# A change to a kernel

A Trainium2 kernel in Tile for eight cores. Each change is traced through the code before it is run; then its result is given, and at the end why.

## The inputs

From the reference program:

~~~python
kernel_name = 'mk_seq_preln_d1_jaxref_r8_4f601a'
_drawn_inputs = setup_float32
def setup_float32(seed: int=0):
    np.random.seed(seed)
    _w = jnp.asarray
    def _L0_attn_setup():
        import jax, jax.numpy as jnp
        import numpy as np
        DIM = 128
        B, T = (4, 512)
        CAP = 10.0
        EPS_N = 1e-06
        EPS_RMS = 1e-08
        def softcap(x, a=CAP):
            return a * jnp.tanh(x / a)
        key = jax.random.key(0)
        k1, k2 = jax.random.split(key)
        x = jax.random.normal(k1, (B, T, DIM), dtype=jnp.float32)
        W = jax.random.normal(k2, (DIM, 4 * DIM), dtype=jnp.float32) / np.sqrt(DIM)
        b = jnp.zeros((4 * DIM,), dtype=jnp.float32)
        input_bias = -jnp.ones((DIM,), dtype=jnp.float32)
        scale = jnp.ones((DIM,), dtype=jnp.float32)
        return {'x': x, 'W': W, 'b': b, 'input_bias': input_bias, 'scale': scale}
    _L0_attn_in = _L0_attn_setup()
    def _L0_ffn_setup():
        import jax, jax.numpy as jnp
        import numpy as np
        B, S, D, H, E, K, F = (1, 128, 128, 16, 8, 2, 512)
        def layernorm(x, g, b, eps=1e-05):
            m = x.mean(-1, keepdims=True)
            v = ((x - m) ** 2).mean(-1, keepdims=True)
            return (x - m) * jax.lax.rsqrt(v + eps) * g + b
        key = jax.random.key(0)
        ks = jax.random.split(key, 8)
        n = lambda k, shape, sc: jax.random.normal(k, shape, dtype=jnp.float32) * sc
        return {'x': n(ks[0], (B, S, D), 1.0), 'w_qkv': n(ks[1], (D, 3 * D), D ** (-0.5)), 'w_o': n(ks[2], (D, D), D ** (-0.5)), 'g1': jnp.ones((D,), jnp.float32), 'b1': jnp.zeros((D,), jnp.float32), 'wg': n(ks[3], (D, E), D ** (-0.5)), 'w1': n(ks[4], (E, D, F), D ** (-0.5)), 'bb1': jnp.zeros((E, F), jnp.float32), 'w2': n(ks[5], (E, F, D), F ** (-0.5)), 'bb2': jnp.zeros((E, D), jnp.float32), 'g2': jnp.ones((D,), jnp.float32), 'b2': jnp.zeros((D,), jnp.float32)}
    _L0_ffn_in = _L0_ffn_setup()
    _d = {'L0_attn_x': _L0_attn_in['x'], 'L0_attn_W': _L0_attn_in['W'], 'L0_attn_b': _L0_attn_in['b'], 'L0_attn_input_bias': _L0_attn_in['input_bias'], 'L0_attn_scale': _L0_attn_in['scale'], 'L0_ffn_w_qkv': _L0_ffn_in['w_qkv'], 'L0_ffn_w_o': _L0_ffn_in['w_o'], 'L0_ffn_g1': _L0_ffn_in['g1'], 'L0_ffn_b1': _L0_ffn_in['b1'], 'L0_ffn_wg': _L0_ffn_in['wg'], 'L0_ffn_w1': _L0_ffn_in['w1'], 'L0_ffn_bb1': _L0_ffn_in['bb1'], 'L0_ffn_w2': _L0_ffn_in['w2'], 'L0_ffn_bb2': _L0_ffn_in['bb2'], 'L0_ffn_g2': _L0_ffn_in['g2'], 'L0_ffn_b2': _L0_ffn_in['b2']}
    _x0 = _d['L0_attn_x']
    _d['L0_attn_x'] = jax.random.normal(jax.random.fold_in(jax.random.key(0), 1), (32, 256, 128), dtype=_x0.dtype)
    del _x0
    return _d
def setup_float32(seed=0):
    import zlib
    import numpy as np
    out = dict(_drawn_inputs(seed))
    spreads = {'L0_attn_b': (0.0, 0.1),
     'L0_attn_input_bias': (-1.0, 0.6),
     'L0_attn_scale': (1.0, 0.2),
     'L0_ffn_g1': (1.0, 0.2),
     'L0_ffn_b1': (0.0, 0.1),
     'L0_ffn_bb1': (0.0, 0.427),
     'L0_ffn_bb2': (0.0, 0.301),
     'L0_ffn_g2': (1.0, 0.2),
     'L0_ffn_b2': (0.0, 0.1)}
    factors = {}
    for name, (base, spread) in spreads.items():
        noise = np.random.default_rng([zlib.crc32(name.encode()), seed]).standard_normal(out[name].shape)
        drawn = base * np.exp(spread * noise) if base else spread * noise
        out[name] = jnp.asarray(drawn.astype(out[name].dtype))
    for name, factor in factors.items():
        out[name] = (out[name] * factor).astype(out[name].dtype)
    return out
def setup_inputs():
    return {k: jnp.asarray(v).astype(jnp.bfloat16) for k, v in setup_float32(0).items()}
~~~

## The kernel

This version passes the check below.

~~~python
import contextlib
from concourse import bass, mybir
from concourse.libnrt import PhysicalAddress, get_dma_mask_from_physical, logical_to_physical_core_id
from concourse.masks import make_identity
BF = mybir.dt.bfloat16
F32 = mybir.dt.float32
I32 = mybir.dt.int32
U32 = mybir.dt.uint32
ACT = mybir.ActivationFunctionType
OP = mybir.AluOpType
AX = mybir.AxisListType
LO, HI = 1e-30, 1e30
def input_shard_spec():
    return {"L0_attn_x": (("core_a", "core_b", "hbm"), None, None)}
def kernel(tc, ins, outs):
    nc = tc.nc
    x_d = ins["L0_attn_x"]
    out_d = outs[0]
    NB, S, D, E = 4, 256, 128, 8
    V, G, A, P, SY = nc.vector, nc.gpsimd, nc.scalar, nc.tensor, nc.sync
    def after(later, earlier):
        tc.add_manual_dep(later.ins, earlier.ins.name,
                          mybir.DependencyInfo(mybir.DependencyClass.NoSync, mybir.DependencyReason.DATA), reason="table order")
    es = contextlib.ExitStack()
    with es:
        cst = es.enter_context(tc.sbuf_pool(name="cst", bufs=1))
        wk = es.enter_context(tc.sbuf_pool(name="wk", bufs=2))
        per = es.enter_context(tc.sbuf_pool(name="per", bufs=1))
        front = es.enter_context(contextlib.ExitStack())
        front.enter_context(tc.block(name="front", schedule_with_timeline_sim=True))
        load_a = A.preload_act_table_set("natural_log_exp_and_others")
        x_n = per.tile([128, 8, D], BF, name="x_n")
        SY.dma_start(out=x_n[:, 0:2], in_=x_d[0].rearrange("(t p) d -> p t d", p=128))
        SY.dma_start(out=x_n[:, 2:4], in_=x_d[1].rearrange("(t p) d -> p t d", p=128))
        W = cst.tile([128, 512], BF, name="W")
        SY.dma_start(out=W[:], in_=ins["L0_attn_W"][:, :])
        SY.dma_start(out=x_n[:, 4:8], in_=x_d[2:4].rearrange("b (t p) d -> p (b t) d", p=128))
        rA = cst.tile([32, 128], BF, name="rA")
        G.memset(rA[:], 0.0)
        rB = cst.tile([64, 128], BF, name="rB")
        SY.dma_start(out=rA[1:5, :], in_=ins["L0_attn_b"][:].rearrange("(g d) -> g d", d=128))
        SY.dma_start(out=rA[0:1, :], in_=ins["L0_attn_input_bias"][:].unsqueeze(0))
        G.memset(rB[:], 0.0)
        SY.dma_start(out=rB[0:1, :], in_=ins["L0_attn_scale"][:].unsqueeze(0))
        SY.dma_start(out=rB[1:2, :], in_=ins["L0_ffn_g1"][:].unsqueeze(0))
        SY.dma_start(out=rB[2:3, :], in_=ins["L0_ffn_b1"][:].unsqueeze(0))
        SY.dma_start(out=rB[32:64, :], in_=ins["L0_ffn_bb1"][:, :].rearrange("e (c p) -> (e c) p", p=128))
        x_sb = per.tile([128, 8, D], BF, name="x_sb")
        SY.dma_start(out=x_sb[:].rearrange("p (b t) d -> p b (t d)", t=2), in_=x_d[:].rearrange("b (p t) d -> p b (t d)", t=2))
        wqkv = cst.tile([128, 384], BF, name="wqkv")
        SY.dma_start(out=wqkv[:], in_=ins["L0_ffn_w_qkv"][:, :])
        wo = cst.tile([128, 128], BF, name="wo")
        SY.dma_start(out=wo[:], in_=ins["L0_ffn_w_o"][:, :])
        wg = cst.tile([128, E], BF, name="wg")
        SY.dma_start(out=wg[:], in_=ins["L0_ffn_wg"][:, :])
        w1 = cst.tile([128, E, 512], BF, name="w1")
        w2 = cst.tile([128, E, 4, 128], BF, name="w2")
        for q in range(2):
            SY.dma_start(out=w1[:, 4 * q:4 * q + 4], in_=ins["L0_ffn_w1"][4 * q:4 * q + 4].rearrange("e d f -> d e f"))
            SY.dma_start(out=w2[:, 4 * q:4 * q + 4], in_=ins["L0_ffn_w2"][4 * q:4 * q + 4].rearrange("e (c f) d -> f e c d", f=128))
        bb2 = cst.tile([E, 128], BF, name="bb2")
        SY.dma_start(out=bb2[:], in_=ins["L0_ffn_bb2"][:, :])
        g2 = cst.tile([128, 128], BF, name="g2")
        SY.dma_start(out=g2[:], in_=ins["L0_ffn_g2"][:].partition_broadcast(128))
        b2 = cst.tile([128, 128], BF, name="b2")
        SY.dma_start(out=b2[:], in_=ins["L0_ffn_b2"][:].partition_broadcast(128))
        ident = cst.tile([128, 128], BF, name="ident")
        make_identity(nc, ident[:])
        mhalf = cst.tile([128, 8], F32, name="mhalf")
        G.memset(mhalf[:], -0.5)
        ebase = cst.tile([128, 4], F32, name="ebase")
        G.memset(ebase[:], 2.718281828459045)
        iota8 = cst.tile([128, E], I32, name="iota8")
        G.iota(iota8[:], pattern=[[1, E]], base=0, channel_multiplier=0)
        io8 = cst.tile([128, E], F32, name="io8")
        G.tensor_copy(out=io8[:], in_=iota8[:])
        ones1 = cst.tile([128, 1], BF, name="ones1")
        V.memset(ones1[:], 1.0)
        eps5 = cst.tile([128, 1], F32, name="eps5")
        V.memset(eps5[:], 1e-5)
        eps8 = cst.tile([128, 1], F32, name="eps8")
        V.memset(eps8[:], 1e-8)
        v9 = per.tile([128, 8, 16, 9], BF, name="v9")
        G.memset(v9[:], 1.0)
        hs = cst.tile([128, 2, 4], F32, name="hs")
        hm = cst.tile([128, 2, 4, 256], BF, name="hm")
        x1 = per.tile([128, 8, D], F32, name="x1")
        xn2 = per.tile([128, 8, D], BF, name="xn2")
        hT = per.tile([128, NB * S], BF, name="hT")
        wgt = per.tile([128, 8, E], F32, name="wgt")
        oN = per.tile([128, 8, D], BF, name="oN")
        acc = per.tile([128, 8, D], F32, name="acc")
        pcB = cst.tile([128, 64], F32, name="pcB")
        gb = cst.tile([128, 4], F32, name="gb")
        dscale = cst.tile([128, 128], BF, name="dscale")
        rd_all = per.tile([128, NB, 2, 16], F32, name="rd_all")
        GRP = ((0, 2), (2, 1), (3, 1))
        mine = [per.tile([128, 2 * n, D], BF, name="mine%d" % i) for i, (_, n) in enumerate(GRP)]
        every = [per.tile([128, 7, n, 2 * D], BF, name="every%d" % i) for i, (_, n) in enumerate(GRP)]
        ps = es.enter_context(tc.psum_pool(name="ps", bufs=2))
        ps1 = es.enter_context(tc.psum_pool(name="ps1", bufs=1))
        ex_i = []
        ylast, hook, tail, fresh = {}, {}, [False, None], {0, 1, 2, 3}
        h1_last, front_done = [None], []
        gates, lnx, last_g = [], [], [None]
        def v_(i):
            if tail[0]:
                if tail[1] is not None:
                    after(i, tail[1])
                tail[1] = i
            return i
        def stats(src, nm, aft=None):
            n = len(src)
            st = wk.tile([128, n, 6], F32, name=nm + "st")
            mv = wk.tile([128, n, 2], F32, name=nm + "mv")
            for t in range(n):
                i = v_(V.bn_stats(out=st[:, t], in_=src[t]))
                if aft is not None:
                    after(i, aft)
            for t in range(n):
                v_(V.bn_aggr(out=mv[:, t], in_=st[:, t]))
            return mv
        def rstd_pool(mv, nm):
            n = mv.shape[1]
            rs = wk.tile([128, n], F32, name=nm + "rs")
            ve = wk.tile([128, n], F32, name=nm + "ve")
            G.tensor_scalar(out=ve[:], in0=mv[:, :, 1], scalar1=1e-5, scalar2=1.0, op0=OP.add, op1=OP.mult)
            G.tensor_tensor(out=rs[:], in0=ve[:], in1=mhalf[:, 0:n], op=OP.pow)
            return rs
        def pow_act(src, power, eps, nm, scale=1.0, shape=(128, 2)):
            l = wk.tile(list(shape), F32, name=nm + "l")
            o = wk.tile(list(shape), F32, name=nm + "o")
            if eps is None:
                i = A.activation(out=l[:], in_=src, func=ACT.Ln, scale=scale)
            else:
                i = A.activation(out=l[:], in_=src, func=ACT.Ln, scale=scale, bias=eps[:, 0:1])
            j = A.activation(out=o[:], in_=l[:], func=ACT.Exp, scale=power)
            lnx.append((i, j))
            return o
        def col(ap, i):
            return ap[:, bass.ds(i, 1)].rearrange("p a d -> p (a d)")
        def unperm(ap):
            return ap.rearrange("d (t p) -> d p t", t=2)
        def tok(ap, t):
            return ap.rearrange("d (p t) -> d p t", t=2)[:, :, t]
        sg, h_v = {}, {}
        def ln1(b, mv, rs):
            xn = wk.tile([128, 2, D], BF, name="xn")
            for t in range(2):
                V.tensor_scalar(out=xn[:, t], in0=x_n[:, 2 * b + t], scalar1=mv[:, t, 0:1], scalar2=rs[:, t:t + 1], op0=OP.subtract, op1=OP.mult)
            xp = ps.tile([128, 256], BF, name="xp", tag="pa")
            for t in range(2):
                P.transpose(out=xp[:, t * 128:(t + 1) * 128], in_=xn[:, t], identity=ident[:])
            xnT = wk.tile([128, 256], BF, name="xnT")
            ev = V.tensor_copy(out=xnT[:], in_=xp[:])
            gA = ps.tile([128, 2, 256], F32, name="gA", tag="sc")
            gB = ps1.tile([128, 2, 256], F32, name="gB", tag=("nd", "pb")[b % 2])
            gp = {0: gA[:, 0], 1: gA[:, 1], 3: gB[:, 0], 2: gB[:, 1]}
            for g in (0, 1, 3, 2):
                P.matmul(gp[g], lhsT=W[:, g * 128:(g + 1) * 128], rhs=xnT[:], start=True, stop=True)
            r = []
            for g, s in ((0, 0.1), (1, 0.5), (3, 1.0), (2, 0.5)):
                o = wk.tile([128, 256], F32, name="g%d" % g, bufs=4)
                gates.append(A.activation(out=o[:], in_=gp[g], func=ACT.Tanh, scale=s, bias=gb[:, g:g + 1]))
                r.append(o)
                if g == 0:
                    Ei = wk.tile([128, 256], F32, name="Ei", bufs=4)
                    gates.append(A.activation(out=Ei[:], in_=o[:], func=ACT.Exp, scale=10.0))
                    r.append(Ei)
                elif g == 1:
                    F = wk.tile([128, 256], F32, name="F", bufs=4)
                    V.tensor_scalar(out=F[:], in0=o[:], scalar1=-0.5, scalar2=0.5, op0=OP.mult, op1=OP.add)
                    r.append(F)
            sg[b] = r
            return ev
        km_all = per.tile([128, NB, 4, 256], BF, name="km_all")
        qm_all = per.tile([128, NB, 4, 256], BF, name="qm_all")
        xT_all = per.tile([128, NB, 256], BF, name="xT_all")
        def pre_s(b):
            ti, Ei, tf, F, tz, to = sg[b]
            ET = wk.tile([128, 256], F32, name="ET", bufs=4)
            G.tensor_tensor(out=ET[:], in0=Ei[:], in1=tz[:], op=OP.mult)
            Mx = wk.tile([128, 256], F32, name="Mx")
            Nn = wk.tile([128, 256], F32, name="Nn", bufs=4)
            Cc = wk.tile([128, 256], F32, name="Cc")
            Co = wk.tile([128, 256], F32, name="Co", bufs=4)
            i0 = V.tensor_tensor_scan(out=Mx[:], data0=F[:], data1=Ei[:], initial=1.0, op0=OP.mult, op1=OP.max)
            i1 = V.tensor_tensor_scan(out=Nn[:], data0=F[:], data1=Ei[:], initial=0.0, op0=OP.mult, op1=OP.add)
            V.scalar_tensor_tensor(out=Nn[:], in0=Mx[:], scalar=1e-6, in1=Nn[:], op0=OP.mult, op1=OP.add)
            i2 = V.tensor_tensor_scan(out=Cc[:], data0=F[:], data1=ET[:], initial=0.0, op0=OP.mult, op1=OP.add)
            if b > 0:
                for i in (i0, i1, i2):
                    after(i, gate_v[min(b, 2)])
                og = wk.tile([128, 256], F32, name="og")
                A.activation(out=og[:], in_=to[:], func=ACT.Copy, scale=0.5, bias=0.5)
                G.tensor_tensor(out=Co[:], in0=og[:], in1=Cc[:], op=OP.mult)
                sg[b] += [Nn, Co]
                return
            V.scalar_tensor_tensor(out=Co[:], in0=to[:], scalar=1.0, in1=Cc[:], op0=OP.add, op1=OP.mult)
            rec = wk.tile([128, 256], F32, name="rec0", bufs=1)
            h = wk.tile([128, 256], BF, name="h")
            for q in range(2):
                z = slice(q * 128, (q + 1) * 128)
                V.reciprocal(out=rec[:, z], in_=Nn[:, z])
            for q in range(2):
                z = slice(q * 128, (q + 1) * 128)
                gate_v[1] = V.scalar_tensor_tensor(out=h[:, z], in0=Co[:, z], scalar=0.5, in1=rec[:, z], op0=OP.mult, op1=OP.mult)
            sg[b].append(h)
        gate_v = {}
        def pre_h(b):
            if b == 0:
                h = sg[b][-1]
            else:
                Nn, Co = sg[b][-2:]
                h = wk.tile([128, 256], BF, name="h")
                rec = pow_act(Nn[:], -1.0, None, "rn", shape=(128, 256))
                V.tensor_tensor(out=h[:], in0=Co[:], in1=rec[:], op=OP.mult)
            yield
            sq = wk.tile([128, 256], BF, name="sq")
            if b == 1:
                A.activation(out=sq[:], in_=h[:], func=ACT.Square)
            else:
                V.tensor_tensor(out=sq[:], in0=h[:], in1=h[:], op=OP.mult)
            hp = ps1.tile([128, 2, 136], F32, name="hp", tag="pb")
            for t in range(2):
                P.matmul(hp[:, t, 0:128], lhsT=tok(h[:], t), rhs=dscale[:], start=True, stop=True)
            for t in range(2):
                P.matmul(hp[:, t, 128:129], lhsT=tok(sq[:], t), rhs=ones1[:], start=True, stop=True)
            yield
            rinv = pow_act(hp[:, :, 128], -0.5, eps8, "ri", scale=1.0 / 128)
            for t in range(2):
                V.scalar_tensor_tensor(out=x1[:, 2 * b + t], in0=hp[:, t, 0:128], scalar=rinv[:, t:t + 1], in1=x_sb[:, 2 * b + t], op0=OP.mult, op1=OP.add)
        def pre_b(b):
            mv = stats([x1[:, 2 * b + t] for t in range(2)], "l2")
            rs = pow_act(mv[:, :, 1], -0.5, eps5, "l2r")
            for t in range(2):
                V.tensor_scalar(out=xn2[:, 2 * b + t], in0=x1[:, 2 * b + t], scalar1=mv[:, t, 0:1], scalar2=rs[:, t:t + 1], op0=OP.subtract, op1=OP.mult)
            yield
            xp2 = ps.tile([128, 256], BF, name="xp2", tag="pa")
            for t in range(2):
                P.transpose(out=xp2[:, t * 128:(t + 1) * 128], in_=xn2[:, 2 * b + t], identity=ident[:])
            xn2T = xT_all[:, b]
            V.tensor_copy(out=xn2T.rearrange("d (p t) -> d p t", t=2), in_=unperm(xp2[:]))
            qp = ps.tile([128, 256], F32, name="qp", tag="pa")
            kp = ps.tile([128, 256], F32, name="kp", tag="pa")
            for g, o in enumerate((qp, kp)):
                P.matmul(o[:], lhsT=wqkv[:, g * 128:(g + 1) * 128], rhs=xn2T, start=True, stop=True)
            vp = (ps1 if b == 0 else ps).tile([128, 2, 128], F32, name="vp", tag="nd" if b == 0 else "pa")
            for t in range(2):
                P.matmul(vp[:, t], lhsT=xn2T[:, t * 128:(t + 1) * 128], rhs=wqkv[:, 256:384], start=True, stop=True)
            qT = wk.tile([128, 256], BF, name="qT")
            V.tensor_copy(out=qT[:], in_=qp[:])
            for z in range(2):
                m = slice(2 * z, 2 * z + 2)
                i = V.tensor_tensor(out=qm_all[:, b, m], in0=hm[:, 0, m], in1=qT[:].unsqueeze(1).to_broadcast([128, 2, 256]), op=OP.mult)
            vo, vi = v9[:, 2 * b:2 * b + 2, :, 0:8], vp[:].rearrange("p t (h i) -> p t h i", i=8)
            if b == 0:
                gate_v[2] = i
                for j in range(4):
                    A.activation(out=km_all[:, b, j], in_=kp[:], func=ACT.Copy, scale=hs[:, 1, j:j + 1])
                    if j == 0:
                        A.activation(out=vo, in_=vi, func=ACT.Copy)
            else:
                kT = wk.tile([128, 256], BF, name="kT")
                A.activation(out=kT[:], in_=kp[:], func=ACT.Copy)
                V.tensor_tensor(out=km_all[:, b], in0=hm[:, 1], in1=kT[:].unsqueeze(1).to_broadcast([128, 4, 256]), op=OP.mult)
                yield
                V.tensor_copy(out=vo, in_=vi)
            yield
        def norm_o(o, rd, nd):
            V.reciprocal(out=rd, in_=nd[:, :, :, 8])
            V.tensor_tensor(out=o.rearrange("p t (h i) -> p t h i", i=8), in0=nd[:, :, :, 0:8],
                            in1=rd.unsqueeze(3).to_broadcast([128, 2, 16, 8]), op=OP.mult)
        def av(b, nd, hd, first, blocks):
            for lhsT, kt, qt in blocks:
                P.matmul(nd[:, qt, hd], lhsT=lhsT, rhs=v9[:, 2 * b + kt, hd], start=first, stop=False, skip_group_check=True)
                first = False
        def attn(b):
            qv, km = qm_all[:, b].rearrange("p m (t q) -> p t m q", t=2), km_all[:, b]
            nd = ps1.tile([128, 2, 16, 9], F32, name="nd")
            prev = None
            for u in range(9):
                if u < 8:
                    j, m = u // 2, 2 * (u % 2)
                    sc = ps.tile([128, 8, 128], F32, name="sc", tag="sc")
                    P.matmul(sc[:, 0:4], lhsT=km[:, j, 0:128], rhs=qv[:, :, m:m + 2], start=True, stop=True)
                    P.matmul(sc[:, 4:6], lhsT=km[:, j, 128:256], rhs=qv[:, 1, m:m + 2], start=True, stop=True)
                    pr = wk.tile([128, 3, 2, 128], BF, name="pr", bufs=6)
                    A.activation(out=pr[:], in_=sc[:, 0:6].rearrange("p (c h) q -> p c h q", h=2), func=ACT.Exp, scale=8 ** -0.5)
                    dv = pr[:, 0:3:2]
                    G.affine_select(out=dv, in_=dv, pattern=[[0, 2], [0, 2], [1, 128]], compare_op=OP.is_ge, fill=0.0, base=0, channel_multiplier=-1)
                    yield
                if u > 0:
                    for j in range(2):
                        av(b, nd, 2 * u - 2 + j, u == 1 and j == 0, ((prev[:, 0, j], 0, 0), (prev[:, 1, j], 0, 1), (prev[:, 2, j], 1, 1)))
                prev = pr
            norm_o(oN[:, 2 * b:2 * b + 2], rd_all[:, b], nd)
            yield
        def attn_exact(b):
            with tc.For_i(0, 4, 1) as m:
                nd = ps1.tile([128, 2, 4, 9], F32, name="nd")
                qx = wk.tile([128, 256], BF, name="qx", bufs=1)
                V.tensor_copy(out=qx[:].unsqueeze(1), in_=qm_all[:].rearrange("p b m q -> p (b m) q")[:, bass.ds(4 * b + m, 1)])
                kx = wk.tile([128, 4, 256], BF, name="kx", bufs=1)
                V.tensor_copy(out=kx[:].unsqueeze(1), in_=km_all[:, bass.ds(b, 1)])
                vx = wk.tile([128, 2, 4, 9], BF, name="vx", bufs=1)
                for j in range(4):
                    V.tensor_copy(out=vx[:, :, j], in_=v9[:, bass.ds(2 * b, 2)].rearrange("p t h i -> p t (h i)")[:, :, bass.ds(36 * j + 9 * m, 9)])
                for j in range(4):
                    for qt in range(2):
                        n = 128 * (qt + 1)
                        sc = ps1.tile([128, 256], F32, name="scx", tag="pb")
                        P.matmul(sc[:, 0:n], lhsT=qx[:, qt * 128:qt * 128 + 128], rhs=kx[:, j, 0:n], start=True, stop=True)
                        sx = wk.tile([128, 256], F32, name="sx")
                        V.tensor_scalar_mul(sx[:, 0:n], sc[:, 0:n], 8 ** -0.5)
                        G.affine_select(out=sx[:, 0:n], in_=sx[:, 0:n], pattern=[[-1, n]], compare_op=OP.is_ge, fill=-3.0e38, base=128 * qt, channel_multiplier=1)
                        nm = wk.tile([128, 1], F32, name="nm")
                        V.tensor_reduce(out=nm[:], in_=sx[:, 0:n], axis=AX.X, op=OP.max, negate=True)
                        px = wk.tile([128, 256], BF, name="px")
                        A.activation(out=px[:, 0:n], in_=sx[:, 0:n], func=ACT.Exp, bias=nm[:, 0:1])
                        tp = ps1.tile([128, 256], BF, name="tp", tag="pb")
                        for kt in range(qt + 1):
                            P.transpose(out=tp[:, kt * 128:(kt + 1) * 128], in_=px[:, kt * 128:(kt + 1) * 128], identity=ident[:])
                        pt = wk.tile([128, 256], BF, name="ptx")
                        V.tensor_copy(out=pt[:, 0:n], in_=tp[:, 0:n])
                        for kt in range(qt + 1):
                            P.matmul(nd[:, qt, j], lhsT=pt[:, kt * 128:(kt + 1) * 128], rhs=vx[:, kt, j],
                                     start=(j == 0 and qt == 0), stop=False, skip_group_check=True)
                rdx = wk.tile([128, 2, 4], F32, name="rdx")
                V.reciprocal(out=rdx[:], in_=nd[:, :, :, 8])
                ox = wk.tile([128, 2, 4, 8], BF, name="ox")
                V.tensor_tensor(out=ox[:], in0=nd[:, :, :, 0:8], in1=rdx[:].unsqueeze(3).to_broadcast([128, 2, 4, 8]), op=OP.mult)
                for j in range(4):
                    V.tensor_copy(out=oN[:, bass.ds(2 * b, 2), bass.ds(32 * j + 8 * m, 8)], in_=ox[:, :, j])
        def post(b, tag="pb"):
            tp = ps1.tile([128, 256], BF, name="otp", tag=tag)
            for t in range(2):
                P.transpose(out=tp[:, t * 128:(t + 1) * 128], in_=col(oN, 2 * b + t), identity=ident[:])
            oT = wk.tile([128, 256], BF, name="oT")
            V.tensor_copy(out=oT[:], in_=tp[:])
            wp = ps1.tile([128, 2, 128], F32, name="wp", tag=tag)
            for t in range(2):
                P.matmul(wp[:, t], lhsT=tok(col(xT_all, b), t), rhs=ident[:], start=True, stop=False)
                P.matmul(wp[:, t], lhsT=tok(oT[:], t), rhs=wo[:], start=False, stop=True)
            yield
            mv = stats([wp[:, t] for t in range(2)], "l3")
            rs = rstd_pool(mv, "l3")
            zz = wk.tile([128, 2, D], BF, name="zz")
            for t in range(2):
                V.tensor_scalar(out=zz[:, t], in0=wp[:, t], scalar1=mv[:, t, 0:1], scalar2=rs[:, t:t + 1], op0=OP.subtract, op1=OP.mult)
            yield
            zp = ps1.tile([128, 256], BF, name="zp", tag=tag)
            for t in range(2):
                P.transpose(out=zp[:, t * 128:(t + 1) * 128], in_=zz[:, t], identity=ident[:])
            V.tensor_scalar(out=hT[:, bass.ds(b * 256, 256)], in0=zp[:], scalar1=pcB[:, 1:2], scalar2=pcB[:, 2:3], op0=OP.mult, op1=OP.add)
            yield
        def route(q, pool=None, tag="pb", later=False, add=False):
            lp = (pool or ps1).tile([128, 4, E], F32, name="lp", tag=tag)
            for t in range(4):
                P.matmul(lp[:, t], lhsT=hT[:, bass.ds(q * 512 + t * 128, 128)], rhs=wg[:], start=True, stop=True)
            lg = wk.tile([128, 4, E], F32, name="lg")
            V.tensor_copy(out=lg[:], in_=lp[:])
            mx = wk.tile([128, 4, 8], F32, name="mx")
            ix = wk.tile([128, 4, 8], U32, name="ix")
            for t in range(4):
                V.max(out=mx[:, t], in_=lg[:, t])
            for t in range(4):
                V.max_index(out=ix[:, t], in_max=mx[:, t], in_values=lg[:, t])
            df = wk.tile([128, 4], F32, name="df")
            V.tensor_tensor(out=df[:], in0=mx[:, :, 1], in1=mx[:, :, 0], op=OP.subtract)
            ex = wk.tile([128, 4], F32, name="ex")
            ex_i.append(G.tensor_tensor(out=ex[:], in0=ebase[:], in1=df[:], op=OP.pow))
            fx = wk.tile([128, 4, 2], F32, name="fx")
            V.tensor_copy(out=fx[:], in_=ix[:, :, 0:2])
            m1 = wk.tile([128, 4, E], F32, name="m1")
            m2 = wk.tile([128, 4, E], F32, name="m2")
            wv = wk.tile([128, 4, 2], F32, name="wv")
            iob = io8[:].unsqueeze(1).to_broadcast([128, 4, E])
            V.tensor_tensor(out=m1[:], in0=iob, in1=fx[:, :, 0:1].to_broadcast([128, 4, E]), op=OP.is_equal)
            V.tensor_tensor(out=m2[:], in0=iob, in1=fx[:, :, 1:2].to_broadcast([128, 4, E]), op=OP.is_equal)
            yield
            V.tensor_scalar_add(wv[:, :, 0], ex[:], 1.0)
            V.reciprocal(out=wv[:, :, 0], in_=wv[:, :, 0])
            V.tensor_tensor(out=wv[:, :, 1], in0=ex[:], in1=wv[:, :, 0], op=OP.mult)
            V.tensor_tensor(out=m1[:], in0=m1[:], in1=wv[:, :, 0:1].to_broadcast([128, 4, E]), op=OP.mult)
            V.tensor_tensor(out=m2[:], in0=m2[:], in1=wv[:, :, 1:2].to_broadcast([128, 4, E]), op=OP.mult)
            V.tensor_tensor(out=wgt[:, bass.ds(4 * q, 4)], in0=m1[:], in1=m2[:], op=OP.add)
            wbb = wk.tile([128, 4, E], BF, name="wbb")
            V.tensor_tensor(out=wbb[:], in0=m1[:], in1=m2[:], op=OP.add)
            if add:
                yield
            wtp = ps1.tile([E, 512], BF, name="wtp", tag="pb")
            for t in range(4):
                i = P.transpose(out=wtp[:, t * 128:(t + 1) * 128], in_=wbb[:, t], identity=ident[:])
                if later:
                    after(i, ylast[1])
            wgtT = wk.tile([E, 512], BF, name="wgtT")
            V.tensor_copy(out=wgtT[:], in_=wtp[:])
            yield
            ini = ps1.tile([128, 4, 128], F32, name="ini", tag="pb")
            for t in range(4):
                i = P.matmul(ini[:, t], lhsT=hT[:, bass.ds(q * 512 + t * 128, 128)], rhs=ident[:], start=(t == 0), stop=False, skip_group_check=True)
                if later:
                    after(i, ylast[2])
            for t in range(4):
                P.matmul(ini[:, t], lhsT=wgtT[:, t * 128:(t + 1) * 128], rhs=bb2[:], start=False, stop=(t == 3), skip_group_check=True)
            if add:
                V.tensor_tensor(out=acc[:, 4 * q:4 * q + 4], in0=acc[:, 4 * q:4 * q + 4], in1=ini[:], op=OP.add)
            else:
                V.tensor_copy(out=acc[:, bass.ds(4 * q, 4)], in_=ini[:])
            yield
        def moe(units, pre=False, hold=0):
            steps, k = [], 0
            ylast.clear()
            for (t0, n, e) in units:
                for c in range(4):
                    steps.append((t0, n, e, c))
            h1s, yps = {}, {}
            def down(i):
                t0, n, e, c = steps[i]
                if c == 0:
                    ys = []
                    for g in range(0, n, 4):
                        tag = ytags[0]
                        ytags.append(ytags.pop(0))
                        pool = ps if tag == "pa" else ps1
                        ys.append(pool.tile([128, 4, 128], F32, name="yp", tag=tag))
                    yps[i // 4] = ys
                ys, h1 = yps[i // 4], h1s[i // 4]
                for t in range(n):
                    ylast[i] = P.matmul(ys[t // 4][:, t % 4], lhsT=h1[:, c, t * 128:(t + 1) * 128], rhs=w2[:, e, c], start=(c == 0 and t % 4 == 0), stop=(c == 3), skip_group_check=True)
                if c == 3:
                    for t in range(n):
                        if t0 + t in fresh:
                            fresh.remove(t0 + t)
                            V.tensor_scalar(out=acc[:, t0 + t], in0=ys[t // 4][:, t % 4], scalar1=wgt[:, t0 + t, e:e + 1], scalar2=None, op0=OP.mult)
                            continue
                        v_(V.scalar_tensor_tensor(out=acc[:, t0 + t], in0=ys[t // 4][:, t % 4], scalar=wgt[:, t0 + t, e:e + 1], in1=acc[:, t0 + t], op0=OP.mult, op1=OP.add))
                        if (t0 + t, e) in hook:
                            next(hook[(t0 + t, e)])
            slots = []
            for i, (t0, n, e, c) in enumerate(steps):
                w = n * 128
                if (c * w) % 1024 == 0:
                    slots.append((t0, w, e, c, max(1, 1024 // w)))
            hqs = []
            def up(again=None):
                k = len(hqs) if again is None else again
                if k == len(slots):
                    return
                t0, w, e, c, m = slots[k]
                if again is None:
                    hqs.append(ps.tile([128, 1024], F32, name="hq", tag="sc"))
                with contextlib.ExitStack() as hp_:
                  if not front_done:
                    hp_.enter_context(tc.high_priority(120))
                  for j in range(m):
                    for z in range(0, w, 512):
                        zz = min(512, w - z)
                        P.matmul(hqs[k][:, j * w + z:j * w + z + zz], lhsT=w1[:, e, (c + j) * 128:(c + j + 1) * 128], rhs=hT[:, t0 * 128 + z:t0 * 128 + z + zz], start=True, stop=True)
            if pre:
                up()
                up()
                yield up
            i = nd_ = 0
            for k, (t0, w, e, c0, m) in enumerate(slots):
                while w == 256 and nd_ < i:
                    down(nd_)
                    nd_ += 1
                while len(hqs) < min(k + 2, len(slots)):
                    up()
                for j in range(m):
                    c = c0 + j
                    if c == 0:
                        h1_last[0] = h1s[i // 4] = wk.tile([128, 4, w], BF, name="h1_%d" % w, bufs=2 if w == 1024 else 3)
                    last_g[0] = A.activation(out=h1s[i // 4][:, c], in_=hqs[k][:, j * w:(j + 1) * w], func=ACT.Gelu_apprx_tanh, bias=pcB[:, 32 + 4 * e + c:33 + 4 * e + c])
                    while nd_ <= min(i - (1 if w == 256 else 2), len(steps) - hold - 1):
                        down(nd_)
                        nd_ += 1
                    i += 1
                    yield
            for i in range(nd_, len(steps)):
                if i == len(steps) - hold:
                    yield
                down(i)
            yield
        def expert_again(e, c):
            i = 4 * e + c
            w1e = wk.tile([128, 128], BF, name="w1e", bufs=1)
            V.tensor_copy(out=w1e[:].unsqueeze(1), in_=w1[:].rearrange("p e (c f) -> p (e c) f", c=4)[:, bass.ds(i, 1)])
            w2e = wk.tile([128, 128], BF, name="w2e", bufs=1)
            V.tensor_copy(out=w2e[:].unsqueeze(1), in_=w2[:].rearrange("p e c d -> p (e c) d")[:, bass.ds(i, 1)])
            be = wk.tile([128, 1], F32, name="be", bufs=1)
            V.tensor_copy(out=be[:], in_=pcB[:, bass.ds(i + 32, 1)])
            we = wk.tile([128, 4, 1], F32, name="we", bufs=1)
            V.tensor_copy(out=we[:], in_=wgt[:, 0:4, bass.ds(e, 1)])
            h1 = wk.tile([128, 512], BF, name="h1x", bufs=1)
            yp = ps1.tile([128, 4, 128], F32, name="yp", tag="nd")
            hq = ps1.tile([128, 512], F32, name="hqx", tag="pb")
            P.matmul(hq[:], lhsT=w1e[:], rhs=hT[:, 0:512], start=True, stop=True)
            A.activation(out=h1[:], in_=hq[:], func=ACT.Gelu_apprx_tanh, bias=be[:])
            for t in range(4):
                P.matmul(yp[:, t], lhsT=h1[:, t * 128:(t + 1) * 128], rhs=w2e[:], start=(t == 0), stop=True, skip_group_check=True)
            for t in range(4):
                V.scalar_tensor_tensor(out=acc[:, t], in0=yp[:, t], scalar=we[:, t], in1=acc[:, t], op0=OP.mult, op1=OP.add)
        def fin(g):
            b0, nb = GRP[g]
            ts = range(2 * b0, 2 * (b0 + nb))
            n = len(ts)
            u = wk.tile([128, n, D], F32, name="u%d" % n)
            mv = stats([acc[:, t] for t in ts], "l4%d" % n)
            if g == 2:
                rs = pow_act(mv[:, :, 1], -0.5, eps5, "l4r")
            else:
                rs = rstd_pool(mv, "l4%d" % n)
            if g == 0:
                for i, t in enumerate(ts):
                    V.tensor_scalar(out=u[:, i], in0=acc[:, t], scalar1=mv[:, i, 0:1], scalar2=rs[:, i:i + 1], op0=OP.subtract, op1=OP.mult)
                G.tensor_tensor(out=u[:], in0=u[:], in1=g2[:].unsqueeze(1).to_broadcast([128, n, D]), op=OP.mult)
                G.tensor_tensor(out=mine[g][:], in0=u[:], in1=x1[:, ts[0]:ts[0] + n], op=OP.add)
                return
            for i, t in enumerate(ts):
                v_(V.scalar_tensor_tensor(out=u[:, i], in0=acc[:, t], scalar=mv[:, i, 0:1], in1=g2[:], op0=OP.subtract, op1=OP.mult))
            yield
            for i, t in enumerate(ts):
                v_(V.scalar_tensor_tensor(out=mine[g][:, i], in0=u[:, i], scalar=rs[:, i:i + 1], in1=x1[:, t], op0=OP.mult, op1=OP.add))
        def send(cc, g):
            sem = cc.sems[g]
            for arm in tc.SwitchCoreId([mybir.EngineType.Pool]):
                rank, node = arm.logical % 8, arm.node_id_4
                phys = [logical_to_physical_core_id(arm.logical - rank + r, node) for r in range(8)]
                dst = PhysicalAddress.from_phys(phys[0], node_id=node)
                masks = [get_dma_mask_from_physical(p_, phys[0]) for p_ in phys]
                if rank:
                    cc.remote_dma(every[g][:, rank - 1], mine[g][:].rearrange("p (b t) d -> p b (t d)", t=2),
                                  remote_sem=sem, pid=dst.pnc, routing_id=dst.rid, dma_engine_mask=masks[rank])
                else:
                    if g == 0:
                        cc.wait_entry_barrier(synchronizes=[])
                    cc.wait_inc(sem, sum(bin(m).count("1") for m in masks[1:]), acquire=[every[g][:]])
        def store(g):
            b0, nb = GRP[g]
            o = out_d.rearrange("(r b) (p t) d -> b p r (t d)", b=4, t=2)
            SY.dma_start(out=out_d[b0:b0 + nb].rearrange("b (p t) d -> p b (t d)", t=2), in_=mine[g][:].rearrange("p (b t) d -> p b (t d)", t=2))
            for i in range(nb):
                SY.dma_start(out=o[b0 + i, :, 1:8], in_=every[g][:, :, i])
        def inter(main, *sides):
            sides = [s for s in sides if s is not None]
            for _ in main:
                for s in sides:
                    next(s, None)
            for s in sides:
                for _ in s:
                    pass
        def run(*gs):
            for g in gs:
                for _ in g:
                    pass
        def chain(*gs):
            for g in gs:
                yield from g
        def first(g, n):
            for _ in range(n):
                yield next(g)
        mv0 = stats([x_n[:, t] for t in range(2)], "l1a")
        rs0 = pow_act(mv0[:, :, 1], -0.5, eps5, "l1a")
        mvs = {1: stats([x_n[:, 2 + t] for t in range(2)], "l11")}
        rss = {1: pow_act(mvs[1][:, :, 1], -0.5, eps5, "l1b")}
        load_s = A.preload_act_table_set("exp_and_others")
        for i, j in lnx:
            after(i, load_a)
            after(load_s, j)
        pt = ps.tile([128, 32], BF, name="pt", tag="pa")
        P.transpose(out=pt[:], in_=rA[:], identity=ident[0:32, 0:32])
        pcA = cst.tile([128, 8], F32, name="pcA")
        V.tensor_copy(out=pcA[:], in_=pt[:, 0:8])
        V.tensor_scalar(out=gb[:, 0:1], in0=pcA[:, 0:1], scalar1=pcA[:, 1:2], scalar2=0.1, op0=OP.add, op1=OP.mult)
        V.tensor_scalar_mul(gb[:, 1:3], pcA[:, 2:4], 0.5)
        V.tensor_copy(out=gb[:, 3:4], in_=pcA[:, 4:5])
        ln1(0, mv0, rs0)
        for b in range(2, 4):
            mvs[b] = stats([x_n[:, 2 * b + t] for t in range(2)], "l1%d" % b)
            rss[b] = rstd_pool(mvs[b], "l1%d" % b)
        for b in range(1, 4):
            ln1(b, mvs[b], rss[b])
        pre_s(0)
        pt2 = ps.tile([128, 64], BF, name="pt2", tag="pa")
        P.transpose(out=pt2[:], in_=rB[:], identity=ident[0:64, 0:64])
        V.tensor_copy(out=pcB[:], in_=pt2[:])
        V.tensor_scalar_mul(dscale[:], ident[:], pcB[:, 0:1])
        run(pre_h(0))
        for g_ in gates:
            after(g_, load_s)
        load6 = A.preload_act_table_set("natural_log_exp_and_others")
        for g_ in gates:
            after(load6, g_)
        V.tensor_reduce(out=hs[:, 0], in_=ident[:].rearrange("p (j m i) -> p m j i", j=4, m=4, i=8), axis=AX.XY, op=OP.add)
        V.tensor_reduce(out=hs[:, 1], in_=ident[:].rearrange("p (j i) -> p j i", j=4), axis=AX.X, op=OP.add)
        for i in range(2):
            V.tensor_copy(out=hm[:, i], in_=hs[:, i].unsqueeze(2).to_broadcast([128, 4, 256]))
        n_ = len(lnx)
        run(pre_b(0))
        pre_s(1)
        run(pre_h(1), pre_b(1))
        pre_s(2)
        run(pre_h(2))
        pre_s(3)
        run(attn(0))
        run(pre_b(2), pre_h(3))
        inter(attn(1), post(0))
        run(pre_b(3))
        r0 = route(0, ps, "pa", add=True)
        inter(attn(2), chain(post(1), first(r0, 2)))
        inter(attn(3), post(2))
        for i, j in lnx[n_:]:
            after(i, load6)
        EH = 4
        ytags = ["pa"]
        ok = wk.tile([128, 2], F32, name="ok")
        okb = wk.tile([128, 2], BF, name="okb")
        fp = ps1.tile([1, 2], F32, name="fp", tag="pb")
        for i, bs in enumerate((range(0, 3), range(3, 4))):
            lim = wk.tile([128, 2], F32, name="lim")
            r_ = rd_all[:, bs[0]:bs[-1] + 1]
            V.tensor_reduce(out=lim[:, 0:1], in_=r_, axis=AX.XYZ, op=OP.max)
            V.tensor_reduce(out=lim[:, 1:2], in_=r_, axis=AX.XYZ, op=OP.min)
            V.tensor_scalar(out=ok[:, i:i + 1], in0=lim[:, 1:2], scalar1=LO, scalar2=1.0, op0=OP.is_ge, op1=OP.mult)
            V.scalar_tensor_tensor(out=okb[:, i:i + 1], in0=lim[:, 0:1], scalar=HI, in1=ok[:, i:i + 1], op0=OP.is_le, op1=OP.mult)
        P.matmul(fp[:], lhsT=ones1[:], rhs=okb[:], start=True, stop=True)
        flag = wk.tile([1, 1], I32, name="flag")
        fsb = wk.tile([1, 2], F32, name="fsb")
        V.tensor_copy(out=fsb[:], in_=fp[:])
        V.tensor_tensor(out=flag[:], in0=fsb[:, 0:1], in1=fsb[:, 1:2], op=OP.add)
        with tc.high_priority(400):
            safe = nc.values_load(flag[0:1, 0:1], min_val=0, max_val=256)
        run(post(3, "nd"))
        W0 = E - 1
        half1 = [e for e in range(E) if not EH <= e < W0]
        wide = moe([(0, 8, e) for e in range(EH, W0)] + [(0, 4, e) for e in range(W0, E)] + [(4, 4, e) for e in half1[:-2]] + [(t, 2, e) for t in (4, 6) for e in half1[-2:]], True)
        narrow = moe([(0, 4, e) for e in range(EH)], hold=4)
        for i in range(4 * EH - 4):
            next(narrow)
            if i == 10:
                run(r0)
        for _ in range(5):
            next(narrow)
        again, h1_ = next(wide), h1_last[0]
        front.close()
        front_done.append(True)
        with tc.If(safe < 256):
            with tc.For_i(0, NB, 1) as b:
                attn_exact(b)
                run(post(b))
            run(route(0))
            with tc.For_i(0, EH - 1, 1) as e:
                with tc.For_i(0, 4, 1) as c:
                    expert_again(e, c)
            for c in range(4):
                hq = ps1.tile([128, 512], F32, name="hqx", tag="pb")
                P.matmul(hq[:], lhsT=w1[:, EH - 1, c * 128:(c + 1) * 128], rhs=hT[:, 0:512], start=True, stop=True)
                A.activation(out=h1_[:, c], in_=hq[:], func=ACT.Gelu_apprx_tanh, bias=pcB[:, 28 + 4 * EH + c:29 + 4 * EH + c])
            again(0)
            again(1)
            A.preload_act_table_set("gelu_apprx_tanh_and_others")
        ytags[:] = ["pa", "nd", "pa", "pb"]
        r1 = route(1, later=True)
        next(r1)
        for i in range(4):
            next(wide)
            if i == 1:
                run(narrow)
        next(r1)
        next(wide)
        run(r1)
        for q in range(2):
            i = G.tensor_tensor(out=x1[:, 4 * q:4 * q + 4], in0=x1[:, 4 * q:4 * q + 4], in1=b2[:].unsqueeze(1).to_broadcast([128, 4, 128]), op=OP.add)
            after(i, ex_i[-1])
        for t_ in every:
            after(G.memset(t_[:], 0.0), ex_i[-1])
        for _ in range(4 * (W0 - EH) - 5):
            next(wide)
        with tc.collective(replica_groups=[list(range(8))], shared_outs=[t_[:] for t_ in every], sems=3) as cc:
            for _ in range(4 * (E - W0) + 2):
                next(wide)
            run(fin(0))
            send(cc, 0)
            store(0)
            for _ in range(19):
                next(wide)
            tail[0] = True
            f1 = fin(1)
            next(f1)
            for _ in range(4):
                next(wide)
            run(f1)
            send(cc, 1)
            store(1)
            n_ = len(lnx)
            f2 = fin(2)
            hook[(7, half1[-1])] = f2
            for _ in range(3):
                next(wide)
            load_f = A.preload_act_table_set("natural_log_exp_and_others")
            after(load_f, last_g[0])
            run(wide, f2)
            for i, j in lnx[n_:]:
                after(i, load_f)
            send(cc, 2)
            store(2)
~~~

## The check

Each version is built for the chip and then run in the instruction-level simulator with its race detector on. The run must end, and the outputs must be finite and agree with the reference within bounds. A version can fail by a data race, a semaphore race, a deadlock, NaN or inf, wrong values, a read of memory that it has not written, or a refusal by the build. The simulator fills memory that was never written with NaN and refuses most reads of bytes that still belong to an earlier tile. Tile gives a tile its slot at its first write; tiles of one tag take their slots in the order in which the code first writes them, while other ready work may be reordered; a deadlock over slots is found when the kernel is built.

## Change 1, to the kernel above

~~~diff
--- before.py
+++ after.py
@@ -101,7 +101,7 @@
         ps1 = es.enter_context(tc.psum_pool(name="ps1", bufs=1))
         ex_i = []
         ylast, hook, tail, fresh = {}, {}, [False, None], {0, 1, 2, 3}
-        h1_last, front_done = [None], []
+        h1_last, front_done = {}, []
         gates, lnx, last_g = [], [], [None]
         def v_(i):
             if tail[0]:
@@ -421,8 +421,10 @@
                 if c == 0:
                     ys = []
                     for g in range(0, n, 4):
-                        tag = ytags[0]
-                        ytags.append(ytags.pop(0))
+                        tag = "pa"
+                        if pre:
+                            tag = ytags[0]
+                            ytags.append(ytags.pop(0))
                         pool = ps if tag == "pa" else ps1
                         ys.append(pool.tile([128, 4, 128], F32, name="yp", tag=tag))
                     yps[i // 4] = ys
@@ -472,7 +474,9 @@
                 for j in range(m):
                     c = c0 + j
                     if c == 0:
-                        h1_last[0] = h1s[i // 4] = wk.tile([128, 4, w], BF, name="h1_%d" % w, bufs=2 if w == 1024 else 3)
+                        h1s[i // 4] = wk.tile([128, 4, w], BF, name="h1_%d" % w, bufs=2 if w == 1024 else 3)
+                        if not pre:
+                            h1_last[e] = h1s[i // 4]
                     last_g[0] = A.activation(out=h1s[i // 4][:, c], in_=hqs[k][:, j * w:(j + 1) * w], func=ACT.Gelu_apprx_tanh, bias=pcB[:, 32 + 4 * e + c:33 + 4 * e + c])
                     while nd_ <= min(i - (1 if w == 256 else 2), len(steps) - hold - 1):
                         down(nd_)
@@ -637,14 +641,15 @@
         W0 = E - 1
         half1 = [e for e in range(E) if not EH <= e < W0]
         wide = moe([(0, 8, e) for e in range(EH, W0)] + [(0, 4, e) for e in range(W0, E)] + [(4, 4, e) for e in half1[:-2]] + [(t, 2, e) for t in (4, 6) for e in half1[-2:]], True)
-        narrow = moe([(0, 4, e) for e in range(EH)], hold=4)
+        narrow = moe([(0, 4, e) for e in range(EH)], hold=8)
         for i in range(4 * EH - 4):
             next(narrow)
             if i == 10:
-                run(r0)
+                with tc.high_priority(150):
+                    run(r0)
         for _ in range(5):
             next(narrow)
-        again, h1_ = next(wide), h1_last[0]
+        again = next(wide)
         front.close()
         front_done.append(True)
         with tc.If(safe < 256):
@@ -652,13 +657,14 @@
                 attn_exact(b)
                 run(post(b))
             run(route(0))
-            with tc.For_i(0, EH - 1, 1) as e:
+            with tc.For_i(0, EH - 2, 1) as e:
                 with tc.For_i(0, 4, 1) as c:
                     expert_again(e, c)
-            for c in range(4):
-                hq = ps1.tile([128, 512], F32, name="hqx", tag="pb")
-                P.matmul(hq[:], lhsT=w1[:, EH - 1, c * 128:(c + 1) * 128], rhs=hT[:, 0:512], start=True, stop=True)
-                A.activation(out=h1_[:, c], in_=hq[:], func=ACT.Gelu_apprx_tanh, bias=pcB[:, 28 + 4 * EH + c:29 + 4 * EH + c])
+            for e in range(EH - 2, EH):
+                for c in range(4):
+                    hq = ps1.tile([128, 512], F32, name="hqx", tag="pb")
+                    P.matmul(hq[:], lhsT=w1[:, e, c * 128:(c + 1) * 128], rhs=hT[:, 0:512], start=True, stop=True)
+                    A.activation(out=h1_last[e][:, c], in_=hq[:], func=ACT.Gelu_apprx_tanh, bias=pcB[:, 32 + 4 * e + c:33 + 4 * e + c])
             again(0)
             again(1)
             A.preload_act_table_set("gelu_apprx_tanh_and_others")
~~~

### Trace

1. The hunks, in order.
   - `h1_last` becomes a dict.
   - `down`: narrow always uses tag "pa" for `yp`; only `pre` (wide) rotates `ytags`.
   - The h1 tile is stored as `h1_last[e]` for narrow only.
   - `hold=4` becomes `hold=8`, and `run(r0)` is wrapped in `tc.high_priority(150)`.
   - `again = next(wide)` no longer captures an h1.
   - In the If, `expert_again` covers `EH - 2` experts, and a Python loop recomputes h1 for e = 2 and 3, touching `hqx` on "pb" and `h1_last[e]`.

2. Does the generator count still land on the hold? Narrow has 4 units × 4 = 16 steps, and w = 512 gives `m` = 2 and 8 slots. The driver calls `next` 12 + 5 = 17 times. `pre` is False, so the first 16 calls yield at steps 0..15.
   - The bound is `min(i - 2, 16 - 8 - 1)` = min(i - 2, 7). Step 2 emits down(0), step 9 emits down(7), and steps 10..15 emit none, so `nd_` stays 8.
   - Call 17 enters `for i in range(8, 16)`; at i = 8, `i == len(steps) - hold` is true and it yields before down(8).
   - `run(narrow)` later emits down(8)..down(15). Nothing is skipped or doubled.

3. Does h1 survive the longer hold? Tag `h1_512` has 3 slots.
   - e=0 takes slot 0, e=1 slot 1, e=2 slot 2. e=3 is first written at step 12 and needs slot 0, whose last reader is down(3), emitted at step 5.
   - e=2 and e=3 then stay live across the If. The next `h1_512` tile is wide's unit (0, 4, 7), which wants slot 1. Its readers, down(4)..down(7), were emitted long before.
   - The following one, (4, 4, 0), wants slot 2, read by down(8)..down(11), emitted by `run(narrow)` at the second wide step. The three wide units in between use `h1_1024`, a separate tag. No slot cycle forms.

4. Dict keys: `h1_last[e]` is set at c == 0, and `e` there comes from `slots[k]`. By the hold all of e = 0..3 are present, with 2 and 3 read in the If. Wide has `pre` True and never overwrites them. The If's Python `for e` rebinds a kernel local; `down`, `up` and the generators unpack their own `e`, so nothing reads the rebound name.

5. Fallback arithmetic. `route(0)` has add False and so copies `ini` into acc[:, 0:4], dropping what experts 0 and 1 had added.
   - The loop `For_i(0, 2, 1)` re-adds e = 0, 1. Experts 2 and 3 have not been added when the If starts, because their downs are held; they must come from rewritten h1.
   - The loop writes all four c of both tiles from the new hT, with bias column 32 + 4e + c: 40..43 for e=2 and 44..47 for e=3. The old form gave 28 + 16 + c = 44 + c for e=3, so the column agrees.
   - down(8)..down(15) afterwards read the rewritten h1, wgt and acc. Each expert is counted once on both paths.

6. PSUM while the If runs: live across it are the two "sc" tiles of wide's `hqs`. Narrow's "pa" tiles for e = 0, 1 have their evacuations traced before it, and e = 2, 3 have not been first written. The If uses "pb" and "nd". `hqx` is one bank ([128, 512] F32 = 2 KiB) and each is read by its Gelu before the next takes "pb". `lhsT=w1[:, e, ...]` uses a Python integer. Eight such rounds run in place of four, with the same operands and legality.

7. New tag rotation. After the reset, `["pa", "nd", "pa", "pb"]` belongs to wide alone.
   - Narrow e=2 takes "pa", e=3 takes "pa", both emitted in `run(narrow)` after wide's second step. Wide's down(0) comes at its step 2: pa and nd.
   - e5 takes pa, pb; e6 pa, nd; (0,4,7) pa; (4,4,0) pb; (4,4,1) pa; (4,4,2) nd; then pa, pb, pa, nd for the two-tile units.
   - "pa" has two slots, so wide e4 waits for narrow e=2's evacuation, whose inputs (wgt 0..3 and acc 0..3) are complete by then. e4's nd tile follows `post(3, "nd")` and the If.

8. Could r1 and wide wait on each other? `wtp` carries an edge from `ylast[1]` and `ini` one from `ylast[2]`.
   - `ylast.clear()` ran when wide started; `run(narrow)` then writes keys 8..15 only, so keys 1 and 2 are wide's: down(1) is emitted at step 3, before the second `next(r1)`, and down(2) at step 4, before `run(r1)`.
   - down(0..2) write pa and nd, not pb, so they do not wait on r1's pb tiles. Their evacuation is down(3) at step 5, traced after r1 wrote wgt 4..7 and acc 4..7.
   - e5's pb tile comes at step 6, after `ini` in code order. The waits run one way: narrow, wide down(0..2), r1, wide down(3).

9. Does raising r0's priority break an order? `run(r0)` comes after the eleventh `next`, at step 10. By then down(0)..down(7) are emitted, so the fresh `tensor_scalar` writes of acc 0..3 (down 3) and e=1's accumulations (down 7) precede `acc += ini` in trace order, and data dependencies keep that.
   - `wtp` and `ini` take "pb" after `fp` in code order. `fp` needs okb from rd_all, all traced earlier, and is freed by the `fsb` copy, which needs nothing from r0.
   - Could `ini` hold pb while an accumulation it needs wants pb? Narrow's yp lives on "pa" and its hq on "sc", so no. `wgtT` and `wbb` have their writers in r0 itself. Priority moves only ready work.
   - r0 is drained inside the `with`, so the context is not left open across a yield.

10. PSUM accumulation in the moved downs: `start=(c == 0 and t % 4 == 0)` opens each yp bank once. The Trainium skill's PSUM page says that clears the bank's bits, so the other columns overwrite on first touch and then accumulate. Narrow e=2, e=3 and wide's tiles are in separate banks, and e4 takes e=2's bank only after its release, so no second clear hits an open group.

11. Tail consumers: `fin(0)` reads acc 0..3 well after `run(narrow)`. Wide's step count is unchanged, so the counts of `next(wide)`, the hook `(7, 7)` and the send order stand. Total additions to acc 0..3 are e = 0..7 plus ini, as before.

12. Weighing: no fault was met. The riskiest new access is the held h1 of e=2, rewritten inside the If and read by down(8)..down(11); it is closed by the three-slot `h1_512` tag together with `run(narrow)` preceding the next claimant of that slot. What remains is scheduler behaviour under the new priority, where no cycle was found. The forecast is a pass.

Verdict before the run: it passes the check (chance of passing: 88 in 100).

### Result

The version passed the check.

## Why change 1 passed

A near version deadlocked:

~~~text
concourse.bass_interp.DeadlockException: Deadlock detected!
Tile wtp_1725 (needed by I-1726, InstMatmult from kernel.py::394) is waiting for a slot of tag 'pb' of pool 'ps1' (bufs=1); all of that tag's slots are held by yp_1696.
Tile yp_2535 (needed by I-2536, InstMatmult from kernel.py::431) is waiting for a slot of tag 'nd' of pool 'ps1' (bufs=1); all of that tag's slots are held by yp_1785.
Tile yp_2686 (needed by I-2687, InstMatmult from kernel.py::431) is waiting for a slot of tag 'pa' of pool 'ps' (bufs=2); all of that tag's slots are held by yp_2567, yp_2631.
If the tiles on a line above must be live at the same time, raise bufs= for their tag or give some of them another tag.
[cut]
~~~

From that version to this one:

~~~diff
--- before.py
+++ after.py
@@ -422,6 +422,8 @@
                     ys = []
                     for g in range(0, n, 4):
-                        tag = ytags[0]
-                        ytags.append(ytags.pop(0))
+                        tag = "pa"
+                        if pre:
+                            tag = ytags[0]
+                            ytags.append(ytags.pop(0))
                         pool = ps if tag == "pa" else ps1
                         ys.append(pool.tile([128, 4, 128], F32, name="yp", tag=tag))
~~~

The easiest place to break was the hand-off of "pb" between wide and `route(1, later=True)`. In `down`, `if pre:` lets only wide consume `ytags`; narrow's e=2 and e=3 take "pa". So after `ytags[:] = ["pa", "nd", "pa", "pb"]`, wide's expert 4 gets pa and nd, and pb first falls to expert 5, whose first down comes at wide's step 6, after `run(r1)`.

Without those lines, narrow's two held experts use up pa and nd, and expert 4's down(0) takes pa and pb before the second `next(r1)`. That matches the message: `wtp_1725` waits for 'pb', held by `yp_1696`, which is expert 4's second tile, the only `yp` on "pb" that the code makes before r1's `wtp`. The tile is released only after down(3)'s evacuation, which accumulates into acc 4..7; the first value there is r1's copy of `ini`, which needs `wtp` first. That is a cycle, so the build stops. The 'nd' and 'pa' lines are likely its wake.

In the kernel before the change a single held expert used one entry, so expert 4 got nd and pa and pb still went to expert 5. Two rules decide it: by the check's text the tiles of one tag are first written in code order, and Tile releases a tile's slot only after every access to that tile.

On a chip. No chip run of this version is shown, and a pass in the simulator leaves that open.

The trace in hindsight. Steps 7 and 8 decided it: the rotation belonging to wide alone, expert 4 on pa and nd, and the one-way order narrow, wide down(0..2), r1, wide down(3). The recounts hold: 17 calls of narrow, down(7) at step 9, keys 8..15 from `run(narrow)`, expert 5's pb tile at step 6. Step 12 names the held h1 as the riskiest access; the near version's run shows the tag rotation was where a neighbouring choice failed, and steps 7 and 8 had already closed it. The pass settles the slot doubts of steps 3, 7, 8 and 9; whether the `safe < 256` arm was taken is not shown, so step 5's fallback arithmetic may be not run.

To carry over. When a change holds back more units of a generator that shares a rotating tag list, replay the list from its reset in code order, and check that no one-slot tag goes to a tile whose release needs a later tile of that same tag.
